# Splitting the last four units of the final row block into two column pieces, so that its relu, transpose-back and layer norm start earlier

A Trainium2 kernel in raw Bass, reviewed for correctness before it was run.

## The reference

~~~python
import numpy as np
import jax
import jax.numpy as jnp
def _softmax(x, axis=-1):
    return jax.nn.softmax(x, axis=axis)
def _gelu(x):
    return jax.nn.gelu(x, approximate=True)
def _silu(x):
    return jax.nn.silu(x)
def _sigmoid(x):
    return jax.nn.sigmoid(x)
def _layernorm(x, axis=-1, eps=1e-05):
    m = jnp.mean(x, axis=axis, keepdims=True)
    v = jnp.var(x, axis=axis, keepdims=True)
    return (x - m) / jnp.sqrt(v + eps)
def _scatter_add(tgt, idx, src, axis=0):
    return tgt.at[idx].add(src)
def _segment_sum(src, seg, n):
    return jax.ops.segment_sum(src, seg, n)
kernel_name = 'mk_adj_resnorm_d1_adj_r2_64b2d9'
def setup_inputs(seed: int=0):
    np.random.seed(seed)
    _w = jnp.asarray
    def _rec_inputs():
        import jax
        import jax.numpy as jnp
        _gk = jax.random.key(seed)
        x = -0.0002928 + 1 * jax.random.normal(jax.random.fold_in(_gk, 1), (8192, 256), jnp.float32)
        _a = jax.random.bernoulli(jax.random.fold_in(_gk, 2), 0.000244141, (8192, 8192))
        _a = jnp.logical_or(_a, jnp.eye(8192, dtype=bool))
        _af = _a.astype(jnp.float32)
        _af = _af * jax.random.uniform(jax.random.fold_in(_gk, 3), (8192, 8192), jnp.float32, 0.05, 1)
        adj = _af
        return (x, adj)
    x, adj = _rec_inputs()
    def _L0_gnn_setup():
        import jax, jax.numpy as jnp
        import numpy as np
        def _bin_sign(v):
            return jnp.sign(v)
        def _bin_sign_z(v):
            return jnp.maximum(jnp.sign(v), 0.0)
        key = jax.random.key(seed)
        k1, k2, k3 = jax.random.split(key, 3)
        N, D_IN, D_OUT = (4096, 256, 256)
        x = jax.random.normal(k1, (N, D_IN), dtype=jnp.float32)
        support = jax.random.uniform(k2, (N, N), dtype=jnp.float32)
        weight = jax.random.normal(k3, (D_OUT, D_IN), dtype=jnp.float32)
        return {'x': x, 'support': support, 'weight': weight}
    _L0_gnn_all = _L0_gnn_setup()
    _L0_gnn_in = {k: v for k, v in _L0_gnn_all.items() if k in ('weight',)}
    del _L0_gnn_all
    return {'x': x, 'adj': adj, 'L0_gnn_weight': _L0_gnn_in['weight']}
def reference(x, adj, L0_gnn_weight):
    import jax
    import jax.numpy as jnp
    def _L0_gnn_ref(x, support, weight):
        import jax, jax.numpy as jnp
        import numpy as np
        def _bin_sign(v):
            return jnp.sign(v)
        def _bin_sign_z(v):
            return jnp.maximum(jnp.sign(v), 0.0)
        bw = _bin_sign(weight)
        ba = _bin_sign_z(x)
        xw = ba @ bw.T
        out = support @ xw
        return jax.nn.relu(out)
    x = _layernorm(x + _L0_gnn_ref(x, adj, L0_gnn_weight), axis=-1)
    return x
_drawn_inputs = setup_inputs
def setup_inputs(seed=0):
    import zlib
    import numpy as np
    out = dict(_drawn_inputs(seed))
    spreads = {}
    factors = {}
    for name, (base, spread) in spreads.items():
        noise = np.random.default_rng([zlib.crc32(name.encode()), seed]).standard_normal(out[name].shape)
        drawn = base * np.exp(spread * noise) if base else spread * noise
        out[name] = jnp.asarray(drawn.astype(out[name].dtype))
    for name, factor in factors.items():
        out[name] = (out[name] * factor).astype(out[name].dtype)
    return out
~~~

## The kernel before

This version passed the check below.

~~~python
import concourse.bass as bass
from concourse import mybir
from contextlib import ExitStack
P = 128
Q = 32
G = P // Q
BANK = 512
def build(nc, x, adj, w, out):
    f32, f32r, bf16 = mybir.dt.float32, mybir.dt.float32r, mybir.dt.bfloat16
    ALU = mybir.AluOpType
    ACT = mybir.ActivationFunctionType
    N, D = x.shape
    MB = BANK
    NT = MB // Q
    MT = MB // P
    NBLK = N // MB
    DH = D // P
    SLOTS = 4
    CH = 8
    KC = N // CH
    KG = KC // G
    KB = KG // Q
    NCHUNK = NBLK * CH
    UK = 2
    UE = UK * MB
    UPC = KB // UK
    UB = CH * UPC
    UNITS = NBLK * UB
    RING = 6
    V_UNITS = 10
    TP = 4
    EPS = 1e-5
    GK = 4
    GROUPS = CH * KB // GK
    UPG = GK // UK
    STEP_BUFS = 2
    BACK_AT = 4
    PIECES = [(NBLK - 1, range(0, MT // 2)), (NBLK, range(MT // 2, MT))]
    kinds = ["V" if n * V_UNITS % UB < V_UNITS else "P" for n in range(UB)] * NBLK
    before = {k: [0] * (UNITS + 1) for k in "PV"}
    for n, kind in enumerate(kinds):
        for k in "PV":
            before[k][n + 1] = before[k][n] + (k == kind)
    assert "VV" not in "".join(kinds) and kinds[-1] == "P"
    def ordinal(n):
        return before[kinds[n]][n]
    X_PIECES = [(0, GK), (GK, GK)] + [(c * KB, KB) for c in range(1, CH)]
    def piece_of_group(g):
        return g if g < KB // GK else g * GK // KB + 1
    adj_v = adj.rearrange("(b t i) (c g k) -> b c g i t k", t=NT, i=Q, c=CH, g=G)
    x_turn = x.rearrange("(c g b j) d -> c g j b d", c=CH, g=G, b=KB)
    x_rows = x.rearrange("(b m p) d -> b p m d", m=MT, p=P)
    out_rows = out.rearrange("(b m p) d -> b p m d", m=MT, p=P)
    w_rows = w.rearrange("(a p) i -> p a i", p=P)
    ctx = ExitStack()
    with ctx:
        def sb(name, shape, dt):
            return ctx.enter_context(nc.sbuf_tensor(name, shape, dt))
        def sem(name):
            return ctx.enter_context(nc.semaphore(name))
        with nc.sbuf_tensor("x_sb", [P, CH * KB, D], f32) as x_sb:
            pass
        xw = sb("xw", [P, CH * KB, D], f32r)
        raw = sb("raw", [P, SLOTS, NT * KG], f32)
        turned = sb("turned", [P, TP, UE], f32)
        hi = sb("hi", [P, RING, UE], f32r)
        lo = sb("lo", [P, RING, UE], f32r)
        rows = sb("rows", [P, MT, D], f32)
        relu = sb("relu", [P, DH, MB], f32)
        ident = sb("ident", [P, P], f32)
        ident_b = sb("ident_b", [P, P], bf16)
        stats = sb("stats", [P, MT, 6], f32)
        mv = sb("mv", [P, MT, 2], f32)
        std = sb("std", [P, MT], f32)
        rstd = sb("rstd", [P, MT], f32)
        shift = sb("shift", [P, MT], f32)
        eps = sb("eps", [P, 1], f32)
        warm = sb("warm", [P, 1], f32)
        flat = [t.rearrange("p a b -> p (a b)") for t in (relu[:], rows[:])]
        step_x = flat[0].bitcast(bf16).rearrange("p (s k d) -> p s k d", s=STEP_BUFS, k=GK)
        step_xT = flat[1].bitcast(bf16).rearrange("p (s k a n) -> p s k a n", s=2, k=GK, a=DH)
        w_sb, w_neg = (flat[1][:, i * DH * D:(i + 1) * DH * D].rearrange("p (a i) -> p a i", a=DH) for i in range(2))
        sign_w = sb("sign_w", [P, DH, D], bf16)
        sign_wT = sb("sign_wT", [P, DH, D], bf16)
        ps = ctx.enter_context(nc.psum_tensor("ps", [P, 8 * BANK], f32))
        acc = [[ps[:, (2 * h + a) * BANK:(2 * h + a + 1) * BANK] for a in range(DH)] for h in range(2)]
        back = ps[:, 6 * BANK:8 * BANK].rearrange("p (m d) -> p m d", m=MT)
        turned_v = ps[:, 4 * BANK:6 * BANK]
        ps_xw = ps[:, 2 * BANK:4 * BANK].rearrange("p (k d) -> p k d", k=GK)
        ps_xT = [ps[:, b * BANK:(b + 1) * BANK].bitcast(bf16).rearrange("p (k a n) -> p k a n", k=GK, a=DH)
                 for b in (6, 7)]
        ps_wT = ps[:, 4 * BANK:5 * BANK].bitcast(bf16)[:, 0:DH * D].rearrange("p (a d) -> p a d", a=DH)
        w_loaded = sem("w_loaded")
        x_loaded = [sem(f"x_loaded{i}") for i in range(len(X_PIECES))]
        halves_loaded = [sem(f"halves_loaded{i}") for i in range(2)]
        adj_loaded = [sem(f"adj_loaded{s}") for s in range(SLOTS)]
        rows_loaded = sem("rows_loaded")
        rows_stored = sem("rows_stored")
        zeroed = sem("zeroed")
        eps_set = sem("eps_set")
        idents_made = sem("idents_made")
        w_negs = sem("w_negs")
        signs_made = sem("signs_made")
        signs_turned = sem("signs_turned")
        signs_copied = sem("signs_copied")
        steps_made = sem("steps_made")
        steps_turned = sem("steps_turned")
        steps_copied = sem("steps_copied")
        xw_made = sem("xw_made")
        xw_copied = sem("xw_copied")
        units_turned = sem("units_turned")
        his_made = sem("his_made")
        p_los_made = sem("p_los_made")
        v_los_made = sem("v_los_made")
        units_used = sem("units_used")
        first_halves = sem("first_halves")
        relus_made = sem("relus_made")
        relus_turned = sem("relus_turned")
        sums_made = sem("sums_made")
        stats_made = sem("stats_made")
        mvs_made = sem("mvs_made")
        stds_made = sem("stds_made")
        rstds_made = sem("rstds_made")
        shifts_made = sem("shifts_made")
        blocks_done = sem("blocks_done")
        last_piece_done = sem("last_piece_done")
        block = ctx.enter_context(nc.Block())
        LOWER, UPPER = range(0, G // 2), range(G // 2, G)
        def raw_view(ch):
            return raw[:, ch % SLOTS, :].rearrange("p (t k) -> p t k", t=NT)
        def start_chunk(eng, ch, quadrants):
            for g in quadrants:
                eng.dma_start(raw_view(ch)[g * Q:(g + 1) * Q],
                              adj_v[ch // CH, ch % CH, g]).then_inc(adj_loaded[ch % SLOTS], 16)
        def start_half(eng, i, quadrants):
            k0, k1 = i * KG // 2, (i + 1) * KG // 2
            for g in quadrants:
                eng.dma_start(raw_view(0)[g * Q:(g + 1) * Q, :, k0:k1],
                              adj_v[0, 0, g, :, :, k0:k1]).then_inc(halves_loaded[i], 16)
        def start_x(eng, i, quadrants):
            first, count = X_PIECES[i]
            c, k = first // KB, first % KB
            for g in quadrants:
                eng.dma_start(x_sb[g * Q:(g + 1) * Q, first:first + count],
                              x_turn[c, g, :, k:k + count]).then_inc(x_loaded[i], 16)
        def issue_at(ch, half):
            early = 4 + 2 * half if ch < CH else max(CH + 3 - ch, 0) + half
            return max(UPC * (ch - SLOTS + 1) + early, 0)
        def x_at(c, half):
            return max(UPC * c - 9 + 2 * half, 0)
        @block.sync
        def _(sp):
            sp.dma_start(w_sb, w_rows).then_inc(w_loaded, 16)
            for i in range(2):
                start_x(sp, i, LOWER)
                start_half(sp, i, LOWER)
            def load_chunk(ch):
                if ch >= SLOTS:
                    sp.wait_ge(units_turned, (ch - SLOTS + 1) * UPC)
                start_chunk(sp, ch, LOWER)
            def store_rows(b):
                sp.wait_ge(blocks_done, b + 1)
                sp.dma_start(out_rows[b], rows[:]).then_inc(rows_stored, 16)
            def load_rows(b):
                if b == 0:
                    sp.wait_ge(xw_made, GROUPS)
                else:
                    sp.wait_ge(rows_stored, b * 16)
                sp.dma_start(rows[:], x_rows[b]).then_inc(rows_loaded, 16)
            start_x(sp, 2, LOWER)
            load_chunk(1)
            for c in range(2, CH):
                for half in range(2):
                    sp.wait_ge(units_turned, x_at(c, half) + 1)
                    start_x(sp, c + 1, LOWER[half:half + 1])
                    sp.wait_ge(units_turned, issue_at(c, half) + 1)
                    start_chunk(sp, c, LOWER[half:half + 1])
            for b in range(1, NBLK):
                for c in range(CH):
                    load_chunk(b * CH + c)
                    if c == 2 and b >= 2:
                        store_rows(b - 2)
                    if c == 3:
                        load_rows(b - 1)
            store_rows(NBLK - 2)
            load_rows(NBLK - 1)
            for b, ms in PIECES:
                if b == NBLK - 1:
                    sp.wait_ge(blocks_done, NBLK)
                else:
                    sp.wait_ge(last_piece_done, 1)
                sp.dma_start(out_rows[NBLK - 1, :, ms[0]:ms[-1] + 1],
                             rows[:, ms[0]:ms[-1] + 1]).then_inc(rows_stored, 16)
            sp.wait_ge(rows_stored, (NBLK - 1 + len(PIECES)) * 16)
        @block.gpsimd
        def _(pool):
            pool.memset(eps[:], EPS).then_inc(eps_set, 1)
            pool.memset(ident[:], 0.0).then_inc(zeroed, 1)
            pool.memset(ident_b[:], 0.0).then_inc(zeroed, 1)
            pool.wait_ge(zeroed, 2)
            for m in (ident, ident_b):
                pool.affine_select(out=m[:], in_=m[:], compare_op=ALU.not_equal, fill=1.0, base=0,
                                   pattern=[[-1, P]], channel_multiplier=1).then_inc(idents_made, 1)
            for n in range(UNITS):
                if kinds[n] == "P":
                    pool.wait_ge(his_made, n + 1)
                    pool.tensor_tensor(lo[:, n % RING], turned[:, ordinal(n) % TP], hi[:, n % RING].bitcast(f32),
                                       ALU.subtract).then_inc(p_los_made, 1)
        @block.scalar
        def _(act):
            def copy_step(n):
                act.wait_ge(steps_turned, n + 1)
                if n >= 2:
                    act.wait_ge(xw_made, n - 1)
                act.activation(step_xT[:, n % 2], ps_xT[n % 2], ACT.Copy).then_inc(steps_copied, 1)
            def copy_xw(n):
                act.wait_ge(xw_made, n + 1)
                act.activation(xw[:, n * GK:(n + 1) * GK], ps_xw, ACT.Copy).then_inc(xw_copied, 1)
            def make_hi(n):
                act.wait_ge(units_turned, n + 1)
                if n >= RING:
                    act.wait_ge(units_used, n - RING + 1)
                src = turned[:, ordinal(n) % TP] if kinds[n] == "P" else turned_v
                act.activation(hi[:, n % RING], src, ACT.Copy).then_inc(his_made, 1)
            def make_relu(b):
                act.wait_ge(first_halves, b + 1)
                if b:
                    act.wait_ge(relus_turned, b * MT)
                for a in range(DH):
                    if a == 1:
                        act.wait_ge(units_used, (b + 1) * UB)
                    act.activation(relu[:, a], acc[b % 2][a], ACT.Relu).then_inc(relus_made, 1)
            def make_std(n, ms):
                act.wait_ge(mvs_made, n + 1)
                act.activation(std[:, ms], mv[:, ms, 1], ACT.Sqrt, bias=eps[:]).then_inc(stds_made, 1)
            def normalise(n, m, last):
                act.wait_ge(shifts_made, n + 1)
                done = act.activation(rows[:, m], rows[:, m], ACT.Identity,
                                      bias=shift[:, m:m + 1], scale=rstd[:, m:m + 1])
                if last:
                    done.then_inc(blocks_done, 1)
            def ending(b, u):
                if u == RING - 1:
                    make_relu(b)
                if u == 18:
                    make_std(b, slice(0, MT))
                if 22 <= u < 22 + MT:
                    normalise(b, u - 22, u - 22 == MT - 1)
            act.wait_ge(eps_set, 1)
            act.activation(warm[:], eps[:], ACT.Copy)
            for i in range(2):
                start_x(act, i, UPPER)
                start_half(act, i, UPPER)
            start_x(act, 2, UPPER)
            start_chunk(act, 1, UPPER)
            for n in range(UNITS):
                make_hi(n)
                if n == 0:
                    copy_step(1)
                for c in range(2, CH):
                    for half in range(2):
                        if n == x_at(c, half):
                            start_x(act, c + 1, UPPER[half:half + 1])
                for ch in range(2, NCHUNK):
                    for half in range(2):
                        if n == issue_at(ch, half):
                            start_chunk(act, ch, UPPER[half:half + 1])
                if n < UB:
                    g = n // UPG
                    if n % UPG and g >= 1:
                        copy_xw(g)
                    if n % UPG and 1 <= g < GROUPS - 1:
                        copy_step(g + 1)
                else:
                    ending(n // UB - 1, n % UB)
            make_relu(NBLK - 1)
            for n, ms in PIECES:
                make_std(n, slice(ms[0], ms[-1] + 1))
            n, ms = PIECES[0]
            for m in ms:
                normalise(n, m, m == ms[-1])
        @block.vector
        def _(dve):
            dve.wait_ge(w_loaded, 16)
            dve.tensor_scalar(w_neg, w_sb, 0.0, None, ALU.is_lt).then_inc(w_negs, 1)
            dve.wait_ge(w_negs, 1)
            dve.scalar_tensor_tensor(out=sign_w[:], in0=w_sb, scalar=0.0, in1=w_neg,
                                     op0=ALU.is_gt, op1=ALU.subtract).then_inc(signs_made, 1)
            def make_step(n):
                dve.wait_ge(x_loaded[piece_of_group(n)], G * 16)
                if n >= STEP_BUFS:
                    dve.wait_ge(steps_turned, n - STEP_BUFS + 1)
                dve.tensor_scalar(step_x[:, n % STEP_BUFS], x_sb[:, n * GK:(n + 1) * GK], 0.0, None,
                                  ALU.is_gt).then_inc(steps_made, 1)
            def turn(n):
                ch, u = n // UPC, n % UPC
                if ch == 0:
                    if u % 2 == 0:
                        dve.wait_ge(halves_loaded[u // 2], G * 16)
                elif u == 0:
                    dve.wait_ge(adj_loaded[ch % SLOTS], (ch // SLOTS + (ch % SLOTS > 0)) * G * 16)
                if kinds[n] == "P":
                    dst = turned[:, ordinal(n) % TP]
                    if ordinal(n) >= TP:
                        dve.wait_ge(p_los_made, ordinal(n) - TP + 1)
                else:
                    dst = turned_v
                    if n == 0:
                        dve.wait_ge(signs_copied, 1)
                    else:
                        dve.wait_ge(v_los_made, ordinal(n))
                src = raw[:, ch % SLOTS, :].rearrange("p (t k j) -> p k t j", t=NT, j=Q)[:, u * UK:(u + 1) * UK]
                dve.transpose(dst.rearrange("p (k t j) -> p k t j", k=UK, j=Q), src).then_inc(units_turned, 1)
            def make_lo(n):
                dve.wait_ge(his_made, n + 1)
                dve.tensor_tensor(lo[:, n % RING], turned_v[:, :],
                                  hi[:, n % RING].bitcast(f32), ALU.subtract).then_inc(v_los_made, 1)
            def add_rows(ms):
                dve.tensor_tensor(rows[:, ms], back[:, ms], rows[:, ms], ALU.add).then_inc(sums_made, 1)
            def make_stats(n, m):
                dve.wait_ge(sums_made, n + 1)
                dve.bn_stats(stats[:, m], rows[:, m]).then_inc(stats_made, 1)
            def make_mv(m):
                return dve.bn_aggr(mv[:, m], stats[:, m])
            def make_rstd(n, ms):
                dve.wait_ge(stds_made, n + 1)
                dve.reciprocal(rstd[:, ms], std[:, ms]).then_inc(rstds_made, 1)
            def make_shift(n, ms):
                dve.wait_ge(rstds_made, n + 1)
                dve.scalar_tensor_tensor(out=shift[:, ms], in0=mv[:, ms, 0], scalar=-1.0, in1=rstd[:, ms],
                                         op0=ALU.mult, op1=ALU.mult).then_inc(shifts_made, 1)
            def ending(b, u):
                whole = slice(0, MT)
                if u == 13:
                    dve.wait_ge(relus_turned, (b + 1) * MT)
                    dve.wait_ge(rows_loaded, (b + 1) * 16)
                    add_rows(whole)
                if u == 14:
                    for m in range(MT):
                        make_stats(b, m)
                if u == 15:
                    dve.wait_ge(stats_made, (b + 1) * MT)
                if u == 16:
                    for m in range(MT):
                        last = make_mv(m)
                    last.then_inc(mvs_made, 1)
                if u == 20:
                    make_rstd(b, whole)
                if u == 21:
                    make_shift(b, whole)
            make_step(0)
            dve.wait_ge(signs_turned, 1)
            dve.tensor_copy(sign_wT[:], ps_wT).then_inc(signs_copied, 1)
            dve.wait_ge(steps_turned, 1)
            dve.tensor_copy(step_xT[:, 0], ps_xT[0]).then_inc(steps_copied, 1)
            dve.wait_ge(xw_made, 1)
            dve.tensor_copy(xw[:, 0:GK], ps_xw).then_inc(xw_copied, 1)
            for n in range(UNITS):
                turn(n)
                if n == 0:
                    make_step(1)
                if n and kinds[n - 1] == "V":
                    make_lo(n - 1)
                c = n // UPC + 1
                if n % UPC == UPC - 1 and c < CH:
                    for g in range(c * KB // GK, (c + 1) * KB // GK):
                        make_step(g)
                if n >= UB:
                    ending(n // UB - 1, n % UB)
            dve.wait_ge(rows_loaded, NBLK * 16)
            for n, ms in PIECES:
                dve.wait_ge(relus_turned, (NBLK - 1) * MT + ms[-1] + 1)
                add_rows(slice(ms[0], ms[-1] + 1))
                for m in ms:
                    make_stats(n, m)
                dve.wait_ge(stats_made, (NBLK - 1) * MT + ms[-1] + 1)
                for m in ms:
                    last = make_mv(m)
                last.then_inc(mvs_made, 1)
            n, ms = PIECES[0]
            make_rstd(n, slice(ms[0], ms[-1] + 1))
            make_shift(n, slice(ms[0], ms[-1] + 1))
            n, ms = PIECES[1]
            make_rstd(n, slice(ms[0], ms[-1] + 1))
            dve.wait_ge(rstds_made, n + 1)
            for m in ms:
                last = dve.tensor_scalar(rows[:, m], rows[:, m], mv[:, m, 0:1], rstd[:, m:m + 1],
                                         ALU.subtract, ALU.mult)
            last.then_inc(last_piece_done, 1)
        @block.tensor
        def _(pe):
            pe.wait_ge(idents_made, 2)
            pe.wait_ge(signs_made, 1)
            for a in range(DH):
                for i in range(DH):
                    last = pe.transpose(ps_wT[:, i, a * P:(a + 1) * P], sign_w[:, a, i * P:(i + 1) * P], ident_b[:])
            last.then_inc(signs_turned, 1)
            def turn_step(n):
                pe.wait_ge(steps_made, n + 1)
                if n >= 2:
                    pe.wait_ge(steps_copied, n - 1)
                for k in range(GK):
                    for i in range(DH):
                        last = pe.transpose(ps_xT[n % 2][:, k, i], step_x[:, n % STEP_BUFS, k, i * P:(i + 1) * P],
                                            ident_b[:])
                last.then_inc(steps_turned, 1)
            def make_xw(n):
                pe.wait_ge(steps_copied, n + 1)
                if n >= 1:
                    pe.wait_ge(xw_copied, n)
                for k in range(GK):
                    for i in range(DH):
                        last = pe.matmul(ps_xw[:, k], step_xT[:, n % 2, k, i], sign_wT[:, i],
                                         start=(i == 0), stop=(i == DH - 1))
                last.then_inc(xw_made, 1)
            def use_unit(n):
                b, u = n // UB, n % UB
                if b == 0 and u % UPG == 0:
                    pe.wait_ge(xw_copied, u // UPG + 1)
                if u == 0 and b >= 2:
                    pe.wait_ge(relus_made, (b - 1) * DH)
                pe.wait_ge(p_los_made if kinds[n] == "P" else v_los_made, ordinal(n) + 1)
                def product(k, a, part):
                    step = u * UK + k
                    return pe.matmul(acc[b % 2][a], xw[:, step, a * P:(a + 1) * P],
                                     part[:, n % RING, k * MB:(k + 1) * MB],
                                     start=(step == 0 and part is hi), stop=(step == CH * KB - 1 and part is lo))
                if u == UB - 1:
                    for a in range(DH):
                        for k in range(UK):
                            for part in (hi, lo):
                                last = product(k, a, part)
                        if a == 0:
                            last.then_inc(first_halves, 1)
                else:
                    for k in range(UK):
                        for a in range(DH):
                            for part in (hi, lo):
                                last = product(k, a, part)
                last.then_inc(units_used, 1)
            def turn_back(b):
                if b:
                    pe.wait_ge(sums_made, b)
                for a in range(DH):
                    pe.wait_ge(relus_made, b * DH + a + 1)
                    for m in range(MT):
                        last = pe.transpose(back[:, m, a * P:(a + 1) * P], relu[:, a, m * P:(m + 1) * P],
                                            ident[:])
                        if a == DH - 1:
                            last.then_inc(relus_turned, 1)
            turn_step(0)
            pe.wait_ge(signs_copied, 1)
            make_xw(0)
            turn_step(1)
            for n in range(UNITS):
                use_unit(n)
                if n < UB and n % UPG == 0:
                    g = n // UPG
                    if g + 1 < GROUPS:
                        make_xw(g + 1)
                    if g + 2 < GROUPS:
                        turn_step(g + 2)
                if n >= UB and n % UB == BACK_AT:
                    turn_back(n // UB - 1)
            turn_back(NBLK - 1)
_INS = ['x', 'adj', 'L0_gnn_weight']
_OUTS = [((8192, 256), 'float32')]
def kernel(**inputs):
    import numpy as _np
    import concourse.bacc as _bacc
    from concourse import mybir as _mybir
    from concourse.bass_utils import run_bass_kernel_spmd as _run
    nc = _bacc.Bacc("TRN2", target_bir_lowering=False, num_devices=1)
    arrays, args = {}, []
    for name in _INS:
        a = _np.ascontiguousarray(inputs[name])
        arrays[f"in_{name}_dram"] = a
        args.append(nc.dram_tensor(f"in_{name}_dram", a.shape, _mybir.dt.from_np(a.dtype), kind="ExternalInput").ap())
    for i, (shape, dtype) in enumerate(_OUTS):
        dt = _mybir.dt.from_np(_np.dtype(dtype))
        args.append(nc.dram_tensor(f"out_{i}_dram", shape, dt, kind="ExternalOutput").ap())
    build(nc, *args)
    r = _run(nc, [arrays], core_ids=[0])
    got = tuple(r.results[0][f"out_{i}_dram"] for i in range(len(_OUTS)))
    return got[0]
~~~

## The change

The end of the kernel is a serial chain: final products, relu, transpose back, row sums, statistics, normalisation and store. The change takes the last `TAIL` = 4 units of block 15 and runs their products first for output columns 0–255 of each accumulator, then for columns 256–511. The first piece can then pass through ScalarE, be transposed back and be normalised while TensorE still accumulates the second piece. A new semaphore, `tail_sums`, marks each finished (piece, half) pair, and the ending code on ScalarE and VectorE is interleaved piece by piece.

~~~diff
--- before.py
+++ after.py
@@ -34,8 +34,9 @@
     GROUPS = CH * KB // GK
     UPG = GK // UK
     STEP_BUFS = 2
     BACK_AT = 4
+    TAIL = 4
     PIECES = [(NBLK - 1, range(0, MT // 2)), (NBLK, range(MT // 2, MT))]
     kinds = ["V" if n * V_UNITS % UB < V_UNITS else "P" for n in range(UB)] * NBLK
     before = {k: [0] * (UNITS + 1) for k in "PV"}
     for n, kind in enumerate(kinds):
@@ -113,8 +114,9 @@
         p_los_made = sem("p_los_made")
         v_los_made = sem("v_los_made")
         units_used = sem("units_used")
         first_halves = sem("first_halves")
+        tail_sums = sem("tail_sums")
         relus_made = sem("relus_made")
         relus_turned = sem("relus_turned")
         sums_made = sem("sums_made")
         stats_made = sem("stats_made")
@@ -272,14 +274,23 @@
                     if n % UPG and 1 <= g < GROUPS - 1:
                         copy_step(g + 1)
                 else:
                     ending(n // UB - 1, n % UB)
-            make_relu(NBLK - 1)
-            for n, ms in PIECES:
-                make_std(n, slice(ms[0], ms[-1] + 1))
+            def make_relu_piece(i):
+                n0, n1 = PIECES[i][1][0] * P, (PIECES[i][1][-1] + 1) * P
+                for a in range(DH):
+                    act.wait_ge(tail_sums, i * DH + a + 1)
+                    act.activation(relu[:, a, n0:n1], acc[(NBLK - 1) % 2][a][:, n0:n1],
+                                   ACT.Relu).then_inc(relus_made, 1)
+            act.wait_ge(relus_turned, (NBLK - 1) * MT)
+            make_relu_piece(0)
             n, ms = PIECES[0]
+            make_std(n, slice(ms[0], ms[-1] + 1))
             for m in ms:
                 normalise(n, m, m == ms[-1])
+            make_relu_piece(1)
+            n, ms = PIECES[1]
+            make_std(n, slice(ms[0], ms[-1] + 1))
         @block.vector
         def _(dve):
             dve.wait_ge(w_loaded, 16)
             dve.tensor_scalar(w_neg, w_sb, 0.0, None, ALU.is_lt).then_inc(w_negs, 1)
@@ -367,9 +378,9 @@
                         make_step(g)
                 if n >= UB:
                     ending(n // UB - 1, n % UB)
             dve.wait_ge(rows_loaded, NBLK * 16)
-            for n, ms in PIECES:
+            def add_piece(n, ms):
                 dve.wait_ge(relus_turned, (NBLK - 1) * MT + ms[-1] + 1)
                 add_rows(slice(ms[0], ms[-1] + 1))
                 for m in ms:
                     make_stats(n, m)
@@ -377,11 +388,13 @@
                 for m in ms:
                     last = make_mv(m)
                 last.then_inc(mvs_made, 1)
             n, ms = PIECES[0]
+            add_piece(n, ms)
             make_rstd(n, slice(ms[0], ms[-1] + 1))
             make_shift(n, slice(ms[0], ms[-1] + 1))
             n, ms = PIECES[1]
+            add_piece(n, ms)
             make_rstd(n, slice(ms[0], ms[-1] + 1))
             dve.wait_ge(rstds_made, n + 1)
             for m in ms:
                 last = dve.tensor_scalar(rows[:, m], rows[:, m], mv[:, m, 0:1], rstd[:, m:m + 1],
@@ -437,8 +450,43 @@
                         for a in range(DH):
                             for part in (hi, lo):
                                 last = product(k, a, part)
                 last.then_inc(units_used, 1)
+            def use_tail():
+                b, first = NBLK - 1, UNITS - TAIL
+                for i, (_, ms) in enumerate(PIECES):
+                    n0, n1 = ms[0] * P, (ms[-1] + 1) * P
+                    for n in range(first, UNITS):
+                        if i == 0:
+                            pe.wait_ge(p_los_made if kinds[n] == "P" else v_los_made, ordinal(n) + 1)
+                        def product(k, a, part):
+                            step = n % UB * UK + k
+                            return pe.matmul(acc[b % 2][a][:, n0:n1], xw[:, step, a * P:(a + 1) * P],
+                                             part[:, n % RING, k * MB + n0:k * MB + n1],
+                                             start=False, stop=(step == CH * KB - 1 and part is lo))
+                        if n < UNITS - 1:
+                            for k in range(UK):
+                                for a in range(DH):
+                                    for part in (hi, lo):
+                                        product(k, a, part)
+                        else:
+                            for a in range(DH):
+                                for k in range(UK):
+                                    for part in (hi, lo):
+                                        last = product(k, a, part)
+                                last.then_inc(tail_sums, 1)
+                        if i == 1 and n == UNITS - 2:
+                            turn_piece(0)
+                turn_piece(1)
+            def turn_piece(i):
+                b = NBLK - 1
+                for a in range(DH):
+                    pe.wait_ge(relus_made, b * DH + i * DH + a + 1)
+                    for m in PIECES[i][1]:
+                        last = pe.transpose(back[:, m, a * P:(a + 1) * P], relu[:, a, m * P:(m + 1) * P],
+                                            ident[:])
+                        if a == DH - 1:
+                            last.then_inc(relus_turned, 1)
             def turn_back(b):
                 if b:
                     pe.wait_ge(sums_made, b)
                 for a in range(DH):
@@ -451,9 +499,9 @@
             turn_step(0)
             pe.wait_ge(signs_copied, 1)
             make_xw(0)
             turn_step(1)
-            for n in range(UNITS):
+            for n in range(UNITS - TAIL):
                 use_unit(n)
                 if n < UB and n % UPG == 0:
                     g = n // UPG
                     if g + 1 < GROUPS:
@@ -461,9 +509,10 @@
                     if g + 2 < GROUPS:
                         turn_step(g + 2)
                 if n >= UB and n % UB == BACK_AT:
                     turn_back(n // UB - 1)
-            turn_back(NBLK - 1)
+            pe.wait_ge(sums_made, NBLK - 1)
+            use_tail()
 _INS = ['x', 'adj', 'L0_gnn_weight']
 _OUTS = [((8192, 256), 'float32')]
 def kernel(**inputs):
     import numpy as _np
~~~

## The check

The check is the build for the chip, then a run in the instruction-level simulator with its race detector on. The run must end, and the outputs must be finite and agree with the reference within bounds. The ways it can end:

A. it passes
B. a data race: two accesses to the same memory (SBUF, PSUM or DRAM) that nothing orders, a PSUM bank conflict among them
C. a semaphore race: a wait that different increments can meet, or an increment or clear that is not ordered with a wait and can change what the wait sees
D. deadlock or hang: instructions wait on each other for ever, whether the build finds the cycle, the simulator stops, or the run times out
E. NaN or inf turns up in an output or on the way
F. wrong values: finite, but they differ from the reference by more than the check allows
G. a read of memory that was never written or still holds another tile's data, or an access out of bounds
H. the build refuses the kernel: no space, an operand or instruction that the hardware rules do not allow, or a check of the builder such as low-precision accumulation
I. the chip stops the program with an error

## The review, before the run

Constants: NBLK=16, UB=32, UNITS=512, RING=6, MT=4, DH=2. The tail is units 508–511, of kinds P, V, P, P.

**Ring and `units_used`.** `use_tail` does not increment `units_used`, so the count ends at 508. The largest wait left is `make_hi(511)`, which needs 511−6+1 = 506. `make_relu(14)` needs 480. Units 508–511 occupy slots 4, 5, 0 and 1, and nothing overwrites them, so the second pass may read them again. The `lo` waits are made once, at `i == 0`, and each implies that `hi` is ready. Safe.

**`first_halves`.** It now reaches 15, and the last wait is for 15. Safe.

**`tail_sums` and `relus_made`.** `tail_sums` is incremented four times, and ScalarE waits for 1, 2, 3, 4. `relus_made` is 30 after block 14. `turn_piece` waits for 31, 32 and then 33, 34. Safe.

**`relus_turned`.** It is 60 after block 14, then 62 and 64. `add_piece` waits for exactly 62 and 64. ScalarE waits for 60 before it overwrites `relu`. Safe.

**`back` (banks 6 and 7).** `pe.wait_ge(sums_made, NBLK - 1)` needs 15, reached at VectorE's unit 493. Piece 0 uses bank 6 and piece 1 uses bank 7, so VectorE's add of piece 0 does not meet the transposes of piece 1. Safe.

**Statistics chain.** `mvs_made`, `stds_made` and `rstds_made` reach 16 and 17, matching `n + 1` for n = 15 and 16. `shifts_made` and `blocks_done` reach 16. The piece slices of `rows`, `mv`, `std`, `rstd` and `shift` are disjoint. `rows_stored` ends at 17·16. Safe.

**Deadlock.** `turn_piece(0)` needs relus 31 and 32, which need `relus_turned` 60 and `tail_sums` 1 and 2, all already signalled. ScalarE's `normalise` of piece 0 needs that turn, and `make_relu_piece(1)` follows it. PE's last unit needs nothing further from ScalarE. No cycle.

**Numerics and indices.** Each column still receives every product once. `start=False` adds onto bits set in step 0 by the full-width `start` matmul. The slice `k * MB + n0` matches the unit's `(k t j)` layout. `stop` falls on step 63. The products and indices are right.

**Accumulators `acc[1][0]` and `acc[1][1]` (banks 2 and 3).** This place deserves the least trust. Each accumulator is exactly one 2 KiB bank, and the pieces are two column halves of that same bank.

After `tail_sums` reaches 1 and 2, ScalarE runs `act.activation(relu[:, a, n0:n1], acc[(NBLK - 1) % 2][a][:, n0:n1], ...)` on columns 0–255. PE goes straight on to piece 1 and writes columns 256–511 of the same two banks, on all 128 partitions. Units 508–510 of piece 1 contain 24 matmuls. PE's next wait on ScalarE is inside `turn_piece(0)`, which comes after unit 510. Nothing orders those 24 matmuls against the two relu reads.

The addresses are disjoint, but the Trainium skill's PSUM page says that a TensorE write and a ScalarE access to one bank × quadrant collide even at disjoint columns. It says to guard by bank, not by address.

The overlap is also likely in time. When `tail_sums` reaches 2, ScalarE reads bank 3 for roughly (172+256)/1.2 ≈ 357 ns. PE issues only two 256-column matmuls on bank 2, about 110 ns each when warm, before it writes bank 3.

The old ending avoided this. It split the halves by `a`, so `first_halves` let ScalarE read one bank while PE finished the other, and a = 1 waited on `units_used`. Everywhere else in the kernel, cross-engine use of a bank is ordered. To remove this conflict, PE could wait for `relus_made` 32 before piece 1, which gives up its overlap with the two relu reads, or the two column pieces could be placed in different banks.

Some doubt remains about whether the race detector judges PSUM by bank or only by bytes. If only by bytes, nothing else found here fails.

A 0.19, B 0.72, C 0.02, D 0.02, E 0.01, F 0.02, G 0.01, H 0.005, I 0.005.

Forecast: B.

## The result

The version failed with a data race.

~~~text
PsumBankConflict: PSUM bank conflict (core 0): Activation READ(ps) and the earlier PE WRITE(ps) both use PSUM bank 2, partitions 0-31, and nothing orders them: the earlier instruction is PE instruction #4477 and engine Activation is only synchronized with PE instructions through #4472. Two engines may not access one 2048-byte PSUM bank within the same 32-partition quadrant at the same time, reads included and whether or not their bytes overlap (here partitions 0-127 on PE and 0-127 on Activation): the bank is one single-ported RAM per partition and the hardware does not arbitrate. On trn2 the NEFF runs to completion and NRT reports TRAINIUM_NC_ERROR_TYPE_PSUM_COLLISION (NRT_EXEC_COMPLETED_WITH_ERR, code 1004), a colliding read can return corrupted data and a colliding Activation or DVE write is mostly dropped; measured for every pairing of a PE write, an Activation read or write and a DVE read or write in one block, clean across quadrants and across banks. Order the two with a semaphore wait, or put them on different banks. (neuron-cc's scheduler fences such pairs, in a pass concourse does not run; Tile serializes the accesses to each PSUM bank.)
Prior Instruction I-10365 :  PE Matmult out=[dt.float32@ps_set+1280:[[4096, 128], [1, 256]]] in=[dt.float32r@hi_set+4352:[[6144, 128], [1, 256]], dt.float32r@xw_set+14336:[[16384, 128], [1, 128]]] start_tensor_calc=False stop_tensor_calc=False tile_size=(128, 128) tile_position=(0, 0) 
Current Instruction I-3366 : ACT Activation wait:S[tail_sums]>=1 out=[dt.float32@relu_set:[[1024, 128], [1, 256]]] in=[dt.float32@ps_set+1024:[[4096, 128], [1, 256]], 0, 1, 0] func=ActivationFunctionType.Relu  update:S[relus_made]++1
~~~

## The repair

A later version passed the same check. Against the failing version:

~~~diff
--- before.py
+++ after.py
@@ -36,6 +36,7 @@
     STEP_BUFS = 2
     BACK_AT = 4
     TAIL = 4
+    HALF = MB // 2
     PIECES = [(NBLK - 1, range(0, MT // 2)), (NBLK, range(MT // 2, MT))]
     kinds = ["V" if n * V_UNITS % UB < V_UNITS else "P" for n in range(UB)] * NBLK
     before = {k: [0] * (UNITS + 1) for k in "PV"}
@@ -87,6 +88,7 @@
         acc = [[ps[:, (2 * h + a) * BANK:(2 * h + a + 1) * BANK] for a in range(DH)] for h in range(2)]
         back = ps[:, 6 * BANK:8 * BANK].rearrange("p (m d) -> p m d", m=MT)
         turned_v = ps[:, 4 * BANK:6 * BANK]
+        tail = [[ps[:, b * BANK:b * BANK + HALF] for b in banks] for banks in ((0, 1), (4, 5))]
         ps_xw = ps[:, 2 * BANK:4 * BANK].rearrange("p (k d) -> p k d", k=GK)
         ps_xT = [ps[:, b * BANK:(b + 1) * BANK].bitcast(bf16).rearrange("p (k a n) -> p k a n", k=GK, a=DH)
                  for b in (6, 7)]
@@ -116,6 +118,8 @@
         units_used = sem("units_used")
         first_halves = sem("first_halves")
         tail_sums = sem("tail_sums")
+        mains_copied = sem("mains_copied")
+        sums_joined = sem("sums_joined")
         relus_made = sem("relus_made")
         relus_turned = sem("relus_turned")
         sums_made = sem("sums_made")
@@ -275,19 +279,14 @@
                         copy_step(g + 1)
                 else:
                     ending(n // UB - 1, n % UB)
-            def make_relu_piece(i):
-                n0, n1 = PIECES[i][1][0] * P, (PIECES[i][1][-1] + 1) * P
-                for a in range(DH):
-                    act.wait_ge(tail_sums, i * DH + a + 1)
-                    act.activation(relu[:, a, n0:n1], acc[(NBLK - 1) % 2][a][:, n0:n1],
-                                   ACT.Relu).then_inc(relus_made, 1)
             act.wait_ge(relus_turned, (NBLK - 1) * MT)
-            make_relu_piece(0)
+            act.wait_ge(units_used, UNITS - TAIL)
+            for a in range(DH):
+                act.activation(relu[:, a], acc[(NBLK - 1) % 2][a], ACT.Copy).then_inc(mains_copied, 1)
             n, ms = PIECES[0]
             make_std(n, slice(ms[0], ms[-1] + 1))
             for m in ms:
                 normalise(n, m, m == ms[-1])
-            make_relu_piece(1)
             n, ms = PIECES[1]
             make_std(n, slice(ms[0], ms[-1] + 1))
         @block.vector
@@ -379,17 +378,30 @@
                 if n >= UB:
                     ending(n // UB - 1, n % UB)
             dve.wait_ge(rows_loaded, NBLK * 16)
-            def add_piece(n, ms):
-                dve.wait_ge(relus_turned, (NBLK - 1) * MT + ms[-1] + 1)
-                add_rows(slice(ms[0], ms[-1] + 1))
+            def count(n, ms):
                 for m in ms:
                     make_stats(n, m)
                 dve.wait_ge(stats_made, (NBLK - 1) * MT + ms[-1] + 1)
                 for m in ms:
                     last = make_mv(m)
                 last.then_inc(mvs_made, 1)
+            def join(i, a):
+                half = slice(i * HALF, (i + 1) * HALF)
+                dve.wait_ge(mains_copied, a + 1)
+                dve.wait_ge(tail_sums, i * DH + a + 1)
+                dve.tensor_tensor(relu[:, a, half], tail[i][a], relu[:, a, half], ALU.add).then_inc(sums_joined, 1)
+            def add_piece(n, ms):
+                dve.wait_ge(relus_turned, (NBLK - 1) * MT + ms[-1] + 1)
+                piece = slice(ms[0], ms[-1] + 1)
+                dve.scalar_tensor_tensor(out=rows[:, piece], in0=back[:, piece], scalar=0.0, in1=rows[:, piece],
+                                         op0=ALU.max, op1=ALU.add).then_inc(sums_made, 1)
+                count(n, ms)
+            join(0, 0)
+            join(0, 1)
             n, ms = PIECES[0]
             add_piece(n, ms)
+            join(1, 0)
+            join(1, 1)
             make_rstd(n, slice(ms[0], ms[-1] + 1))
             make_shift(n, slice(ms[0], ms[-1] + 1))
             n, ms = PIECES[1]
@@ -433,11 +445,13 @@
                 if u == 0 and b >= 2:
                     pe.wait_ge(relus_made, (b - 1) * DH)
                 pe.wait_ge(p_los_made if kinds[n] == "P" else v_los_made, ordinal(n) + 1)
+                last_step = CH * KB - 1 - (TAIL * UK if b == NBLK - 1 else 0)
                 def product(k, a, part):
                     step = u * UK + k
                     return pe.matmul(acc[b % 2][a], xw[:, step, a * P:(a + 1) * P],
                                      part[:, n % RING, k * MB:(k + 1) * MB],
-                                     start=(step == 0 and part is hi), stop=(step == CH * KB - 1 and part is lo))
+                                     start=(step == 0 and part is hi),
+                                     stop=(step == last_step and part is lo))
                 if u == UB - 1:
                     for a in range(DH):
                         for k in range(UK):
@@ -452,17 +466,19 @@
                                 last = product(k, a, part)
                 last.then_inc(units_used, 1)
             def use_tail():
-                b, first = NBLK - 1, UNITS - TAIL
-                for i, (_, ms) in enumerate(PIECES):
-                    n0, n1 = ms[0] * P, (ms[-1] + 1) * P
-                    for n in range(first, UNITS):
+                for i in range(2):
+                    n0 = i * HALF
+                    for n in range(UNITS - TAIL, UNITS):
                         if i == 0:
                             pe.wait_ge(p_los_made if kinds[n] == "P" else v_los_made, ordinal(n) + 1)
+                        if i == 1 and n == UNITS - TAIL:
+                            pe.wait_ge(v_los_made, ordinal(UNITS - 3) + 1)
                         def product(k, a, part):
                             step = n % UB * UK + k
-                            return pe.matmul(acc[b % 2][a][:, n0:n1], xw[:, step, a * P:(a + 1) * P],
-                                             part[:, n % RING, k * MB + n0:k * MB + n1],
-                                             start=False, stop=(step == CH * KB - 1 and part is lo))
+                            return pe.matmul(tail[i][a], xw[:, step, a * P:(a + 1) * P],
+                                             part[:, n % RING, k * MB + n0:k * MB + n0 + HALF],
+                                             start=(n == UNITS - TAIL and k == 0 and part is hi),
+                                             stop=(step == CH * KB - 1 and part is lo))
                         if n < UNITS - 1:
                             for k in range(UK):
                                 for a in range(DH):
@@ -474,13 +490,12 @@
                                     for part in (hi, lo):
                                         last = product(k, a, part)
                                 last.then_inc(tail_sums, 1)
-                        if i == 1 and n == UNITS - 2:
+                        if i == 1 and n == UNITS - TAIL + 1:
                             turn_piece(0)
                 turn_piece(1)
             def turn_piece(i):
-                b = NBLK - 1
                 for a in range(DH):
-                    pe.wait_ge(relus_made, b * DH + i * DH + a + 1)
+                    pe.wait_ge(sums_joined, i * DH + a + 1)
                     for m in PIECES[i][1]:
                         last = pe.transpose(back[:, m, a * P:(a + 1) * P], relu[:, a, m * P:(m + 1) * P],
                                             ident[:])
@@ -511,6 +526,7 @@
                 if n >= UB and n % UB == BACK_AT:
                     turn_back(n // UB - 1)
             pe.wait_ge(sums_made, NBLK - 1)
+            pe.wait_ge(relus_made, (NBLK - 1) * DH)
             use_tail()
 _INS = ['x', 'adj', 'L0_gnn_weight']
 _OUTS = [((8192, 256), 'float32')]
~~~

## Which parts matter

Each of these was run through the same check:

- only the part of the repair at lines 39 to 90 (from `PIECES = [(NBLK - 1, range(0, MT // 2)), (NBLK, range(MT // 2, MT))]`) of the failing version: failed with a data race, as before
- the repair without its part at lines 440 to 465 (from `start=(step == 0 and part is hi), stop=(step == CH * KB - 1 and part i`) of the failing version: failed with a data race, as before
- the repair without its part at lines 477 to 514 (from `if i == 1 and n == UNITS - 2:`) of the failing version: deadlocked ("DeadlockException: Deadlock detected! / simulate(): machine quiescent with 46 timeline(s) still parked — deadlock: /   core 0 I-10398: parked on DeviceAcquire { device: Engine { engine: PE, component: WAIT_STAGE }, role: OTHER, parts: DeviceParts { mask: 65535, mode: 0 } }")

## Why

**The fault.** `acc[(NBLK - 1) % 2][a]` is `acc[1][a]`: bank 2 for a = 0 and bank 3 for a = 1, each exactly one 512-column bank. The change splits these banks by column. ScalarE reads one piece with `act.activation(relu[:, a, n0:n1], acc[(NBLK - 1) % 2][a][:, n0:n1],`. PE writes the other with `pe.matmul(acc[b % 2][a][:, n0:n1], ...`. ScalarE's wait, `act.wait_ge(tail_sums, i * DH + a + 1)`, orders its piece-0 read of each bank after pass 0's products on that bank. Nothing makes pass 1 wait for that read. PE's first wait on the new relus is in `turn_piece(0)`, after unit 510 of pass 1, which is 24 matmuls too late.

**The message, counted out.** The read starts at `ps_set+1024`, which is bank 2, column 0. The write starts at `ps_set+1280`, which is bank 2, column 256. Its `xw_set+14336` gives 14336/256 = step 56 with a = 0. Its `hi_set+4352` is 4·1024 + 256: ring slot 4, k = 0, n0 = 256. That is unit 508 and the first matmul of pass 1.

The first `tail_sums` increment sits on the last a = 0 product of unit 511 in pass 0. Four a = 1 products follow, and then comes pass 1. This agrees with the tool's numbers: synchronized through #4472, conflict at #4477. The columns are disjoint, but the checker judges by bank and quadrant. By reading, the a = 1 relu and pass 1's writes to bank 3 are equally unordered. The run reports only the first pair.

**What removes it.** `tail = [[...] for banks in ((0, 1), (4, 5))]` and the matmul into `tail[i][a]` give each piece its own banks. Banks 2 and 3 now end with unit 507. ScalarE copies them after `act.wait_ge(units_used, UNITS - TAIL)`, and PE does not write them again. VectorE's `join` reads banks 0 and 1 while pass 1 writes banks 4 and 5. This removes the shared bank, so it is a cure and not a silencing of the check.

The rest of the scheme follows from the move:
- The new banks hold old data, so each new group needs a `start`.
- The two partial sums are added in `join`.
- Relu has to come after that sum, so ScalarE uses `ACT.Copy` and VectorE applies `op0=ALU.max`.

**The part runs.** The definitions alone still race, because no matmul uses them. The repair without lines 440–465 keeps the tail products in `acc`, and it races too. That part also holds the changed `stop` flag, so the run does not isolate the flag.

Without lines 477–514 the program deadlocks. The waiter, in code order, is PE in `turn_piece(0)`, after pass 1's unit 510, at `pe.wait_ge(relus_made, b * DH + i * DH + a + 1)`, which asks for 31. The rest of the repair has deleted `make_relu_piece`, so blocks 0–14 give only 30. No instruction makes the missing increment. VectorE's wait for `relus_turned` 62 comes after both joins of piece 0 and depends on that PE turn. The `sums_joined` wait is therefore needed because the producer changed. It is not itself the cure for the race.

**Lines that add no order, by count (not run).**
- `pe.wait_ge(relus_made, (NBLK - 1) * DH)` asks for 30, which `turn_back(14)` already awaited.
- The `v_los_made` wait at `i == 1` repeats the one made for unit 509 in pass 0.
- Moving `turn_piece(0)` to after unit 509 only changes timing.

**Not settled.** A smaller change, PE waiting for `relus_made` 32 before pass 1, was not run. It would order both pairs, at the cost of the overlap between pass 1 and the two relu reads. No run shows whether the failing version's values would have been right.

## On a chip

Yes, whenever a relu read and a pass-1 matmul on the same bank overlap in time: the run would be expected to end with status 1004, and the read could return wrong data, which could then reach the output. This rests on the Trainium skill's PSUM page, which reports TensorE writes colliding with ScalarE reads in one bank × quadrant even at disjoint columns, and on the tool message. No chip run of this kernel is shown.

## The review in hindsight

The review was right and named the exact place. The deciding step was to map the two column pieces back to physical banks ("the pieces are two column halves of that same bank") and then to look for PE's next wait on ScalarE, finding it only inside `turn_piece(0)` after 24 matmuls. The doubt it left open, whether the detector judges by bank or by bytes, is closed by the message: by bank and quadrant.

One real but small flaw is the timing argument. "about 110 ns each when warm" applies a matmul rate that no page gives for float32r operands. The timing was argued for bank 3, while the tool reported bank 2; the review had already called both relu reads unordered, so this is no contradiction. At the review's own rates, four a = 1 matmuls (about 440 ns) separate the first `tail_sums` increment from pass 1, longer than its 357 ns read, so bank 2 would look safe in time. The checker asks only for an ordering, and none exists.

Of its two suggestions, separate banks is the one the later version took.

## What to carry to other kernels

When an accumulator is split so that one engine can drain the first part while TensorE fills the second, work out the bank of each part, not just the columns: disjoint columns of one 2 KiB bank still conflict in the same 32-partition quadrant. A producer's semaphore orders the read after the first part; look separately for what holds the next writes to that bank back until the read is done. If each piece moves to a bank of its own that holds old data, as here, each new group needs its own `start` (unless, on trn2, the region is memset to 0 first and no matmul has `start`), nonlinear steps must wait until the partial sums are joined, and every wait that counts on a removed producer's increments must move too, or it hangs as the partial repair did.
